# A change to a kernel

A Trainium2 kernel in raw Bass. Each change is traced through the code before it is run; then its result is given, and at the end why.

## The inputs

From the reference program:

~~~python
kernel_name = 'mk_cond_seq_d2_seqx_r4_04b5e0'
~~~

The reference program's inputs, by name, type and shape:

~~~text
x: float32 [2, 1024, 256]
cond_1024: float32 [2, 256]
mask_BxS_bk1: bool [2, 1024]
L0_cond_qkv_w: float32 [768, 256]
L0_cond_qkv_b: float32 [768]
L0_cond_proj_w: float32 [256, 256]
L0_cond_proj_b: float32 [256]
L0_cond_fc1_w: float32 [1024, 256]
L0_cond_fc1_b: float32 [1024]
L0_cond_fc2_w: float32 [256, 1024]
L0_cond_fc2_b: float32 [256]
L0_cond_ada_w: float32 [1536, 256]
L0_cond_ada_b: float32 [1536]
L1_cond_ln_g: float32 [256]
L1_cond_ln_b: float32 [256]
L1_cond_Wg: float32 [256, 256]
L1_cond_bg: float32 [256]
L1_cond_Wb: float32 [256, 256]
L1_cond_bb: float32 [256]
L1_cond_Wqkv: float32 [768, 256]
L1_cond_bqkv: float32 [768]
L1_cond_Wp: float32 [256, 256]
L1_cond_bp: float32 [256]
L1_cond_W1: float32 [1024, 256]
L1_cond_b1: float32 [1024]
L1_cond_W2: float32 [256, 1024]
L1_cond_b2: float32 [256]
~~~

## The kernel

This version passes the check below. Parts that the changes do not touch are left out, as marked.

~~~python
# ... lines 1 to 4 stand in the diff
from concourse import mybir
ALU = mybir.AluOpType
ACT = mybir.ActivationFunctionType
AX = mybir.AxisListType
F32 = mybir.dt.float32
BF16 = mybir.dt.bfloat16
U8 = mybir.dt.uint8
P = 128
B, N, C = 2, 1024, 256
H, HD = 16, 16
MLP = 4 * C
TT = N // P
CC = C // P
HG = 4
GROUPS = H // HG
QW = 512
QH = N // QW
TQ = QW // P
KT = N // P
ITEMS = GROUPS * QH
STEPS = ITEMS * KT
FC = MLP // P
TB = 4
BW = N // TB
LAYERS = 2
UNITS = LAYERS * B
EPS = (1e-6, 1e-5)
GELU_SCALE = (2.0 / math.pi) ** 0.5
GELU_CUBE = 0.044715
MASKED = -float(2 ** 30)
PARTS_Q = (0, 0, 0, 1, 1, 2)
PARTS_K = (0, 1, 2, 0, 1, 0)
ROW_MASK = len(PARTS_Q) * HD
ROW_MAX = ROW_MASK + 1
ROWS = ROW_MAX + 3
NA, NM, NJ = 2, 3, 2
LEAD = 12
VW = HD + 1
CW = 32
SLOTS = 3
COLS = dict(qk0=0, qk1=4, fc1=8, mod=16, lng=28, lnb=30)
NCOLS = 32
ROWV = ("v0", "v1", "proj0", "proj1", "fc2", "gate_msa", "gate_mlp", "gamma", "beta", "ln_g", "ln_b")
def schedule():
    plan = []
    def norm(u, k):
# ... lines 51 to 59 stand in the diff
        if u >= B:
            return [x for th in range(2) for x in (*half(th), [("stats", u, 1, th)] + [("fin", u, t) for t in range(4 * th, 4 * th + 4)])]
        n = norm(u, 1)
# ... lines 63 to 72 stand in the diff
        u, i, m = step // STEPS, step // KT % ITEMS, 4 * (step % KT) + k
        if u >= UNITS:
            return []
        return [("smax", u, i, m)] + ([("neg", u, i)] if m == 4 * KT - 1 else [])
# ... lines 77 to 90 stand in the diff
            if k % 2:
                plan += side.pop(0) if side else []
        plan += max_rows(step - 2)
    for steps in side:
        plan += steps
# ... lines 96 to 101 stand in the diff
        for i in range(ITEMS):
            for s in range(KT):
                step = u * STEPS + i * KT + s + LEAD
                extra = list(side.pop(0)) if side else []
                if i == ITEMS - 1 and s > 0 and not last:
                    extra.append(("v", u + 1, s - 1))
                if i == 0 and s == 0 and u > 0:
                    extra.append(("v", u, KT - 1))
                if s == 1 and u * ITEMS + i > 0:
                    extra.append(("oT", *divmod(u * ITEMS + i - 1, ITEMS)))
# ... lines 112 to 127 stand in the diff
                    plan.append(("load", u, 3))
                if (i, s) == (4, 7 if u else 1) and not last:
                    plan.append(("load", u + 1, 0))
                if (i, s) == (6, 1) and not last:
                    plan.append(("load", u + 1, 1))
        assert not side, len(side)
    plan += [("pv", u, ITEMS - 1, KT - 1), ("evac", u, ITEMS - 1), ("oT", u, ITEMS - 1)]
    for steps in end[3:]:
        plan += steps
    return plan
def taker(e):
    kind = e[0]
    if kind in ("mod", "rows", "v", "oT", "proj", "fc2"):
        return "dve"
    if kind == "qk":
        return "dve" if e[1] // B == 0 and e[2] < 4 else "act"
# ... lines 144 to 149 stand in the diff
    order = []
    for e in plan:
        if (w := taker(e)) is not None:
# ... lines 153 to 166 stand in the diff
        seen[e[0]] = seen.get(e[0], 0) + 1
        counts[e] = seen[e[0]]
    scratch = nc.dram_tensor("qk_parts", (2, 2, 3, C, N), BF16, kind="Internal").ap()
    mask_rows = nc.dram_tensor("mask_rows", (3, 2, N), BF16, kind="Internal").ap()
    with ExitStack() as ctx:
# ... lines 172 to 175 left out
        def sem(name):
            return ctx.enter_context(nc.semaphore(name))
        xs = sb("xs", [P, B * TT, C])
        xn = sb("xn", [P, 4, C])
        stat = sb("stat", [P, TT, 6])
        mv = sb("mv", [P, TT, 2])
        rstd = sb("rstd", [P, 2, TT])
        power = sb("power", [P, TT])
        hT = sb("hT", [P, CC, N])
        qf = sb("qf", [P, 2, 512])
        parts = sb("parts", [P, 2, 3, 512], BF16)
        qs = [sb(f"qs{i}", [P, HG, N], BF16) for i in range(SLOTS)]
        ks = [sb(f"ks{i}", [P, HG, N], BF16) for i in range(SLOTS)]
# ... lines 189 to 194 left out
        oraw = sb("oraw", [P, 2, QW])
# ... lines 196 to 198 left out
        tmp = sb("tmp", [P, 2, C])
        ge = sb("ge", [P, FC, BW])
        gi = sb("gi", [P, 2, 2, BW])
        wqkv = [sb(f"wqkv{i}", [P, CC, 3 * C]) for i in range(LAYERS)]
        wproj = [sb(f"wproj{i}", [P, CC, C]) for i in range(LAYERS)]
        wfc1 = sb("wfc1", [P, CC, MLP])
        wfc2 = sb("wfc2", [P, FC, C])
        col = sb("col", [P, NCOLS])
        row = sb("row", [P, len(ROWV), C])
        gate = sb("gate", [P, B, 4, C])
        gbias = sb("gbias", [P, B, 2, C])
        modc = sb("modc", [P, 12, B])
        l1c = sb("l1c", [P, 4, B])
        cs = sb("cs", [P, CC, B])
        sig = sb("sig", [P, 2, CC, B])
        sc = sb("sc", [P, CC, B])
        vq = sb("vq", [P, B, N], BF16)
        idf = sb("idf", [P, P])
        idb = sb("idb", [P, P], BF16)
        wada = prob[:, :, :, :].rearrange("p a h q -> p (a h q)")[:, 0:CC * 6 * C].rearrange("p (k n) -> p k n", k=CC)
        gef = ge[:, :, :].rearrange("p f t -> p (f t)")
        wg = gef[:, 0:512].rearrange("p (k n) -> p k n", k=CC)
# ... lines 221 to 243 stand in the diff
        s_modc = sem("s_modc")
        s_rows = sem("s_rows")
        job_full = sem("job_full")
        job_act = sem("job_act")
        job_dve = sem("job_dve")
        job_out = {"act": job_act, "dve": job_dve}
        dve_self = sem("dve_self")
        pool_self = sem("pool_self")
        stats_done = sem("stats_done")
# ... lines 253 to 259 stand in the diff
        exp_done = sem("exp_done")
        pv_done = sem("pv_done")
        acc_out = sem("acc_out")
        mx_full = sem("mx_full")
# ... lines 264 to 274 left out
        def slot(u, g):
            return (u * GROUPS + g) % SLOTS
        def loads(u, g):
            return (u * GROUPS + g) // SLOTS + 1
        def item(u, i):
            return u * ITEMS + i
        def wait_bank(eng, e):
            n = jobs[e][0]
            if n >= NJ:
                _, w, c = jobs[order[n - NJ]]
                eng.wait_ge(job_out[w], c)
            return J[n % NJ]
        def job_ready(eng, e):
            eng.wait_ge(job_full, jobs[e][0] + 1)
            return J[jobs[e][0] % NJ]
        def job_taken(eng, e):
            _, w, c = jobs[e]
            eng.wait_ge(job_out[w], c)
# ... lines 293 to 310 stand in the diff
                side, cc, th = j // 4, j // 2 % 2, j % 2
                dst = scratch[u % 2, side, :, cc * P:(cc + 1) * P, th * 512:(th + 1) * 512]
                sp.dma_start(dst.rearrange("r c n -> c r n"), parts[:, (n - 1) % 2, :, :]).then_inc(stored[(n - 1) % 2], 16)
            def load_group(u, g):
                s = slot(u, g)
                jn = counts[("qk", u, 5 if g < 2 else 7)]
# ... lines 317 to 322 stand in the diff
                    sp.wait_ge(mx_full, counts[("smax", pu, 2 * pg + 1, 31)])
                rows_h = slice(g * HG * HD, (g + 1) * HG * HD)
                for dst, side, which in ((qs[s], 0, PARTS_Q), (ks[s], 1, PARTS_K)):
                    for r, part in enumerate(which):
                        sp.dma_start(dst[r * HD:(r + 1) * HD, :, :],
                                     scratch[u % 2, side, part, rows_h, :].rearrange("(h d) n -> d h n", d=HD)).then_inc(loaded[s], 16)
                kind = u if u < B else 2
                for side, dst in enumerate((qs[s], ks[s])):
                    sp.dma_start(dst[ROW_MASK:ROW_MASK + 1, :, :],
                                 mask_rows[kind:kind + 1, side:side + 1, :].to_broadcast([1, HG, N])).then_inc(loaded[s], 16)
            def put_max(u, i):
                e = ("mrow", u, i)
                job_taken(sp, e)
                s, qh = slot(u, i // 2), i % 2
                k = item(u, i) % 2
                for part in range(3):
                    sp.dma_start(qs[s][ROW_MAX + part:ROW_MAX + part + 1, :, qh * QW:(qh + 1) * QW],
# ... lines 340 to 347 stand in the diff
                elif e[0] == "mrow":
                    put_max(e[1], e[2])
                elif e[0] == "fin":
                    _, u, t = e
                    sp.wait_ge(fin_x, counts[e])
                    sp.dma_start(out[u % B, t * P:(t + 1) * P, :], xn[:, t % 4, :]).then_inc(s_out[t % 4], 16)
                elif e[0] == "load":
                    load_group(e[1], e[2])
            for k in range(4):
# ... lines 357 to 367 stand in the diff
                                       start=(k == 0), stop=(k == CC - 1))
                mm.then_inc(job_full, 1)
            def rows_(b, n):
                bank_ = wait_bank(pe, ("rows", b, n))
                w, v = ((wada[:, :, 2 * C:3 * C], scB), (wada[:, :, 5 * C:6 * C], scB), (wg, cB), (wb, cB))[n]
                for k in range(CC):
                    mm = pe.matmul(bank_[:, 0:C], v[:, k, b, :], w[:, k, :], start=(k == 0), stop=(k == CC - 1))
                mm.then_inc(job_full, 1)
            def lnT(e):
                _, u, k, th, cc = e
                bank_ = wait_bank(pe, e)
                pe.wait_ge(xn_done, 4 * counts[("xn", u, k, th)])
                for t in range(4):
                    mm = pe.transpose(bank_[:, t * P:(t + 1) * P], xn[:, t, cc * P:(cc + 1) * P], idf[:, :])
                mm.then_inc(job_full, 1)
            def qk(e):
                _, u, j = e
                side, cc, th = j // 4, j // 2 % 2, j % 2
                bank_ = wait_bank(pe, e)
                pe.wait_ge(s_w[f"qkv{u // B}"], 16)
                job_taken(pe, ("lnT", u, 0, th, CC - 1))
                for k in range(CC):
                    mm = pe.matmul(bank_[:, :], wqkv[u // B][:, k, side * C + cc * P:side * C + (cc + 1) * P],
                                   hT[:, k, th * 512:(th + 1) * 512], start=(k == 0), stop=(k == CC - 1))
                mm.then_inc(job_full, 1)
# ... lines 393 to 430 left out
            def pv(e):
# ... lines 432 to 436 left out
                if s == 0:
                    if item(u, i) > 0:
                        pe.wait_ge(acc_out, item(u, i))
                    else:
                        pe.wait_ge(s_acc, 1)
# ... lines 442 to 452 left out
            def opT(e):
                _, u, th, cc = e
# ... lines 455 to 459 left out
            def proj(e):
                _, u, t = e
                bank_ = wait_bank(pe, e)
                pe.wait_ge(s_w[f"proj{u // B}"], 16)
                job_taken(pe, ("opT", u, t // 4, CC - 1))
                for k in range(CC):
                    mm = pe.matmul(bank_[:, 0:C], oT[:, k, t * P:(t + 1) * P], wproj[u // B][:, k, :],
                                   start=(k == 0), stop=(k == CC - 1))
                mm.then_inc(job_full, 1)
            def fc1(e):
                _, u, tb, f2 = e
                bank_ = wait_bank(pe, e)
                pe.wait_ge(s_w["fc1"], 16)
                job_taken(pe, ("lnT", u, 1, tb // 2, CC - 1))
                for f in range(2):
                    for k in range(CC):
                        c0 = (2 * f2 + f) * P
                        mm = pe.matmul(bank_[:, f * BW:(f + 1) * BW], wfc1[:, k, c0:c0 + P], hT[:, k, tb * BW:(tb + 1) * BW],
                                       start=(k == 0), stop=(k == CC - 1))
                mm.then_inc(job_full, 1)
            def fc2(e):
                _, u, tb, t = e
                bank_ = wait_bank(pe, e)
                pe.wait_ge(s_w["fc2"], 16)
                pe.wait_ge(gelu_done, counts[("gelu", u, tb, FC // 2 - 1)])
                for f in range(FC):
                    mm = pe.matmul(bank_[:, 0:C], ge[:, f, t * P:(t + 1) * P], wfc2[:, f, :], start=(f == 0), stop=(f == FC - 1))
                mm.then_inc(job_full, 1)
            pe.wait_ge(s_id, 2)
# ... lines 489 to 495 stand in the diff
                    does[e[0]](e)
        @block.scalar
# ... lines 498 to 512 stand in the diff
                    a, b_ = l1c[:, cc, u % B:u % B + 1], l1c[:, 2 + cc, u % B:u % B + 1]
                bank_ = job_ready(act, e)
                act.activation(hT[:, cc, th * 512:(th + 1) * 512], bank_[:, :], ACT.Identity, bias=b_, scale=a).then_inc(job_act, 1)
            def qk(e):
                _, u, j = e
                n = counts[e]
                side, cc = j // 4, j // 2 % 2
# ... lines 520 to 526 stand in the diff
                bank_ = job_ready(act, e)
                if k >= 2:
                    act.wait_ge(mrow_in[k % 2], 48 * (k // 2))
                act.activation(mrow[:, k % 2, :], bank_[0:3 * HG, :], ACT.Identity).then_inc(job_act, 1)
            def st(e):
                _, u, i, s, h = e
                n = counts[e]
# ... lines 534 to 538 left out
            def evac(e):
                n = item(e[1], e[2])
                act.wait_ge(pv_done, KT * (n + 1))
                if n >= 2:
                    job_taken(act, ("oT", *divmod(n - 2, ITEMS)))
                act.activation(oraw[:, n % 2, :], acc[:, :], ACT.Identity).then_inc(acc_out, 1)
            def opT(e):
                _, u, th, cc = e
                bank_ = job_ready(act, e)
                act.activation(oT[:, cc, th * 512:(th + 1) * 512], bank_[:, :], ACT.Identity).then_inc(job_act, 1)
            def fc1(e):
                _, u, tb, f2 = e
# ... lines 551 to 553 left out
                if tb > 0:
                    act.wait_ge(job_full, jobs[("fc2", u, tb - 1, 1)][0] + 1)
# ... lines 556 to 558 left out
                for k in range(2):
                    b_ = col[:, COLS["fc1"] + 2 * f2 + k:COLS["fc1"] + 2 * f2 + k + 1]
                    act.activation(gi[:, (n - 1) % 2, k, :], bank_[:, k * BW:(k + 1) * BW], ACT.Square, bias=b_)
                    i = act.activation(ge[:, 2 * f2 + k, :], bank_[:, k * BW:(k + 1) * BW], ACT.Identity, bias=b_)
                i.then_inc(job_act, 1)
            def tanh(e):
                n = counts[e]
# ... lines 566 to 568 left out
            does = dict(lnT=lnT, mrow=mrow_, st=st, evac=evac, opT=opT, fc1=fc1, tanh=tanh)
            for e in plan:
                if e[0] in does:
                    does[e[0]](e)
                elif e[0] == "qk" and taker(e) == "act":
                    qk(e)
        @block.vector
        def _(dve):
            own = [0]
            def link(ins):
                own[0] += 1
# ... lines 580 to 614 stand in the diff
                if n < 2:
                    link(dve.tensor_tensor(gbias[:, b, n, :], gate[:, b, n, :], R[("proj0", "fc2")[n]], ALU.mult))
                if n == 1:
                    link(dve.tensor_scalar(gate[:, b, n, :], gate[:, b, n, :], 0.5, None, ALU.mult))
                if n == 3:
                    link(dve.tensor_tensor(tmp[:, 0, :], gate[:, b, 2, :], R["ln_b"], ALU.mult))
                    link(dve.tensor_tensor(gate[:, b, 3, :], gate[:, b, 3, :], tmp[:, 0, :], ALU.add))
                    i = dve.tensor_tensor(gate[:, b, 2, :], gate[:, b, 2, :], R["ln_g"], ALU.mult)
                    link(i)
                    if b == B - 1:
                        dve.memset(rec[:, :, :, :], 0.0).then_inc(s_rows, 1)
            def stats(e):
# ... lines 627 to 633 stand in the diff
                for t in range(4 * th, 4 * th + 4):
                    i = dve.bn_aggr(mv[:, t, :], stat[:, t, :])
                i.then_inc(stats_done, 1)
                dve.wait_ge(stats_done, counts[e])
            def xn_(e):
                _, u, k, th = e
                dve.wait_ge(rstd_done, counts[("stats", u, k, th)])
                n = counts[e]
                if n > 1:
                    prev = [p for p in plan[:plan.index(e)] if p[0] == "lnT"][-1]
                    dve.wait_ge(job_full, jobs[prev][0] + 1)
                if th == 0 and (before := sum(p[0] == "fin" for p in plan[:plan.index(e)])):
                    for k4 in range(4):
                        dve.wait_ge(s_out[k4], 16 * before // 4)
                for t in range(4):
                    tt = 4 * th + t
                    dve.tensor_scalar(xn[:, t, :], xs[:, (u % B) * TT + tt, :], mv[:, tt, 0:1], rstd[:, 1, tt:tt + 1],
                                      ALU.subtract, ALU.mult).then_inc(xn_done, 1)
            def qk(e):
                _, u, j = e
                n = counts[e]
                cc, th = j // 2 % 2, j % 2
# ... lines 656 to 664 stand in the diff
                if u > 0:
                    dve.wait_ge(pv_done, counts[("pv", u - 1, ITEMS - 1, t)])
                dve.tensor_tensor(va[:, t, :, 0:HD], bank_[:, 0:C].rearrange("p (h d) -> p h d", h=H),
                                  R[f"v{u // B}"].rearrange("p (h d) -> p h d", h=H), ALU.add).then_inc(job_dve, 1)
            def smax(e):
                _, u, i, m = e
                n = counts[e]
                dve.wait_ge(mx_full, n)
                dve.tensor_reduce(mx[:, item(u, i) % 2, m // 2, m % 2:m % 2 + 1], M[(n - 1) % NM][:, :], AX.X, ALU.max).then_inc(mx_out, 1)
            def neg(e):
                k = item(e[1], e[2])
                dve.wait_ge(mx_out, counts[("smax", e[1], e[2], 31)])
# ... lines 677 to 680 left out
            def oT_(e):
                _, u, i = e
                k = item(u, i)
                bank_ = job_ready(dve, e)
                o = bank_[:, :].rearrange("p (t h w) -> p t h w", t=TQ, w=CW)
                r = rec[:, k % 2, :, :]
                link(dve.reciprocal(r, o[:, :, :, HD]))
# ... lines 688 to 690 left out
                if i < 2 and u > 0:
                    dve.wait_ge(job_full, jobs[("opT", u - 1, i, CC - 1)][0] + 1)
                dst = otok[:, qh * TQ:(qh + 1) * TQ, g * HG * HD:(g + 1) * HG * HD].rearrange("p t (h d) -> p t h d", h=HG)
                dve.tensor_tensor(dst, o[:, :, :, 0:HD], r.rearrange("p t (h o) -> p t h o", o=1).to_broadcast([P, TQ, HG, HD]),
                                  ALU.mult).then_inc(job_dve, 1)
            def residual(e, t, k):
# ... lines 697 to 699 left out
                if k == 0 or t == 0:
                    dve.wait_ge(biased, counts[("bias_in", u, k)])
                if u < B:
                    link(dve.tensor_tensor(tmp[:, t % 2, :], bank_[:, 0:C], gate[:, u % B, k, :], ALU.mult))
                    dve.tensor_tensor(xt, tmp[:, t % 2, :], xt, ALU.add).then_inc(job_dve, 1)
                else:
                    dve.tensor_tensor(xt, bank_[:, 0:C], xt, ALU.add).then_inc(job_dve, 1)
                if t % 4 == 3:
                    dve.wait_ge(job_dve, jobs[e][2])
            def gelu(e):
                _, u, tb, f2 = e
                n = counts[e]
                dve.wait_ge(tanh_done, n)
                y = ge[:, 2 * f2:2 * f2 + 2, :]
                dve.scalar_tensor_tensor(out=y, in0=gi[:, (n - 1) % 2, :, :], scalar=1.0, in1=y, op0=ALU.add,
                                         op1=ALU.mult).then_inc(gelu_done, 1)
            def fin(e):
# ... lines 717 to 719 left out
                n = counts[e]
                if t % 4 == 0:
                    dve.wait_ge(rstd_done, counts[("stats", u, 1, t // 4)])
# ... lines 723 to 725 left out
                link(dve.tensor_scalar(xn[:, k, :], xs[:, b * TT + t, :], mv[:, t, 0:1], rstd[:, 1, t:t + 1], ALU.subtract, ALU.mult))
                link(dve.tensor_tensor(xn[:, k, :], xn[:, k, :], gate[:, b, 2, :], ALU.mult))
                link(dve.tensor_tensor(xn[:, k, :], xn[:, k, :], gate[:, b, 3, :], ALU.add))
                dve.tensor_tensor(xn[:, k, :], xn[:, k, :], xs[:, b * TT + t, :], ALU.add).then_inc(fin_x, 1)
# ... lines 730 to 746 stand in the diff
            def link(ins):
                own[0] += 1
                ins.then_inc(pool_self, 1)
                pool.wait_ge(pool_self, own[0])
            link(pool.memset(idf[:, :], 0.0))
            pool.affine_select(out=idf[:, :], in_=idf[:, :], compare_op=ALU.not_equal, fill=1.0, base=0,
                               pattern=[[-1, P]], channel_multiplier=1).then_inc(s_id, 1)
# ... lines 754 to 763 stand in the diff
                ts = slice(4 * th, 4 * th + 4)
                pool.wait_ge(stats_done, counts[e])
                pool.wait_ge(s_const, 1)
                readers = [p for p in plan[:plan.index(e)] if p[0] == "fin" or p[0] == "xn" and p[3] == th]
                if readers and readers[-1][0] == "xn":
                    pool.wait_ge(xn_done, 4 * counts[readers[-1]])
                elif readers:
# ... lines 771 to 777 stand in the diff
                if n > 2:
                    pool.wait_ge(stored[k], 16 * ((n - 1) // 2))
                f = qf[:, k, :]
# ... lines 781 to 787 stand in the diff
                pool.wait_ge(neg_done, n + 1)
                if n >= 2:
                    pool.wait_ge(job_full, jobs[("mrow", *divmod(n - 2, ITEMS))][0] + 1)
                f = negm[:, k, :]
                link(pool.tensor_scalar(mpart[:, k, 0, :], f, 1.0, 0.0, ALU.mult, ALU.add))
                link(pool.tensor_tensor(f, f, mpart[:, k, 0, :], ALU.subtract))
                link(pool.tensor_scalar(mpart[:, k, 1, :], f, 1.0, 0.0, ALU.mult, ALU.add))
                pool.tensor_tensor(mpart[:, k, 2, :], f, mpart[:, k, 1, :], ALU.subtract).then_inc(mpart_done, 1)
            def bias_in(e):
                _, u, k = e
                pool.wait_ge(xn_done, 4 * counts[("xn", u, k, 1)])
                if u == 0 and k == 0:
                    pool.wait_ge(s_rows, 1)
                bias = gbias[:, u % B, k, :] if u < B else row[:, ROWV.index("proj1"), :]
                for t in range(TT):
                    xt = xs[:, (u % B) * TT + t, :]
                    i = pool.tensor_tensor(xt, xt, bias, ALU.add)
                i.then_inc(biased, 1)
            def fc1(e):
                _, u, tb, f2 = e
                n = counts[e]
                g = gi[:, (n - 1) % 2, :, :]
# ... lines 810 to 819 stand in the diff
    from concourse.bass_utils import run_bass_kernel_spmd
    a = {n: np.asarray(v) for n, v in inputs.items()}
    def t(w):
        return np.ascontiguousarray(w.T)
    def chunks(v):
        return v.reshape(-1, P).T
    w1 = a["L1_cond_Wqkv"].reshape(C, 3, C).transpose(1, 0, 2).reshape(3 * C, C)
    b1 = a["L1_cond_bqkv"].reshape(C, 3).T.reshape(3 * C)
    b0, ada = a["L0_cond_qkv_b"], a["L0_cond_ada_b"].reshape(6, C)
    cols = np.concatenate([
        chunks(b0[:2 * C]), chunks(b1[:2 * C]), chunks(a["L0_cond_fc1_b"]),
        chunks(ada[0]), chunks(ada[1]), chunks(ada[3]), chunks(ada[4]), chunks(a["L1_cond_bg"]), chunks(a["L1_cond_bb"]),
        chunks(a["L1_cond_ln_g"]), chunks(a["L1_cond_ln_b"])], axis=1)
    rows = np.stack([b0[2 * C:], b1[2 * C:], a["L0_cond_proj_b"], a["L1_cond_bp"], a["L0_cond_fc2_b"], ada[2], ada[5],
                     a["L1_cond_bg"], a["L1_cond_bb"], a["L1_cond_ln_g"], a["L1_cond_ln_b"]])
    arrays = {
        "x": a["x"], "cT": t(a["cond_1024"]), "mask": a["mask_BxS_bk1"],
        "adaT": t(a["L0_cond_ada_w"]), "WgT": t(a["L1_cond_Wg"]), "WbT": t(a["L1_cond_Wb"]),
        "qkvT0": t(a["L0_cond_qkv_w"]), "qkvT1": t(w1), "projT0": t(a["L0_cond_proj_w"]), "projT1": t(a["L1_cond_Wp"]),
        "fc1T": t(a["L0_cond_fc1_w"]), "fc2T": t(a["L0_cond_fc2_w"]), "cols": cols, "rows": rows,
# ... lines 840 to 842 left out
    args = [nc.dram_tensor(n, v.shape, mybir.dt.from_np(v.dtype), kind="ExternalInput").ap() for n, v in arrays.items()]
    args.append(nc.dram_tensor("out_0", (B, N, C), F32, kind="ExternalOutput").ap())
# ... lines 845 to 847 left out
~~~

## The check

Each version is built for the chip and then run in the instruction-level simulator with its race detector on. The run must end, and the outputs must be finite and agree with the reference within bounds. A version can fail by a data race, a semaphore race, a deadlock, NaN or inf, wrong values, a read of memory that it has not written, or a refusal by the build. The simulator fills memory that was never written with NaN and refuses most reads of bytes that still belong to an earlier tile. The race detector takes semaphore waits and drains, with what follows from them, as order. Queue order serves between TensorE's matmuls and transposes, except in the row-tile case below; on another engine it does not order a compute instruction's write after an earlier compute instruction's read, whatever the distance. It also counts as data races, when nothing orders them, two engines on one PSUM bank and 32-partition quadrant, reads included; two matmuls from different row tiles of one tiling mode into one bank and quadrant; and two Pool instructions in which different Q7 cores both read or both write the same 16 partitions, the cores being counted from each operand's start partition. A wait on an engine's compute instruction covers its earlier compute instructions. Most reads of SBUF or PSUM bytes last written under another tensor's name are refused, padding included.

## Change 1, to the kernel above

~~~diff
--- before.py
+++ after.py
@@ -1,4 +1,3 @@
-import itertools
 import math
 from contextlib import ExitStack
 import concourse.bass as bass
@@ -51,9 +50,7 @@
         return [[("stats", u, k, 0)], [("stats", u, k, 1)],
                 *[[("xn", u, k, th)] + [("lnT", u, k, th, cc) for cc in range(CC)] for th in range(2)]]
     def before(u):
-        steps = [*norm(u, 0), *[[("qk", u, j), ("qk", u, j + 1)] for j in (0, 4, 2, 6)]]
-        steps[-1].append(("bias_in", u, 0))
-        return steps
+        return [*norm(u, 0), *[[("qk", u, j), ("qk", u, j + 4)] for j in range(4)], [("bias_in", u, 0)]]
     def after(u):
         def half(th):
             return [[("opT", u, th, cc) for cc in range(CC)], [("proj", u, t) for t in range(4 * th, 4 * th + 4)]]
@@ -63,10 +60,10 @@
         steps = [*half(0), n[0], *half(1), *n[1:]]
         steps[-1].append(("bias_in", u, 1))
         for tb in range(TB):
-            f = [[("fc1", u, tb, k)] for k in range(4)]
-            g = [[("tanh", u, tb, k)] for k in range(4)]
-            o = [[("gelu", u, tb, k)] for k in range(4)]
-            steps += [f[0] + f[1], g[0] + g[1], o[0] + o[1] + f[2] + f[3], g[2] + g[3], o[2] + o[3],
+            f = [("fc1", u, tb, k) for k in range(4)]
+            g = [("tanh", u, tb, k) for k in range(4)]
+            o = [("gelu", u, tb, k) for k in range(4)]
+            steps += [[f[0]], [g[0], f[1]], [o[0], g[1]], [f[2], o[1]], [g[2], f[3]], [o[2], g[3]], [o[3]],
                       [("fc2", u, tb, 0), ("fc2", u, tb, 1)]]
         return steps
     def maxima(step, k):
@@ -77,14 +74,12 @@
     def max_rows(step):
         u, i = step // STEPS, step // KT % ITEMS
         return [("mrow", u, i)] if step % KT == KT - 1 and 0 <= u < UNITS else []
-    plan += [("mod",)]
     first = before(0)
-    for steps in first[:6]:
-        plan += steps
-    plan.append(("load", 0, 0))
-    side = first[6:] + [[("load", 0, 1)]] + [[("rows", b, k) for k in range(4)] for b in range(B)]
-    side += [[("v", 0, t), ("v", 0, t + 1)] for t in range(0, TT, 2)] + [[("load", 0, 2)]]
-    side = side[:5] + [x for pair in itertools.zip_longest(side[5:], before(1), fillvalue=[]) for x in pair]
+    plan += first[0] + first[1] + [("mod", 0)] + first[2]
+    plan += [("qk", 0, 0), ("qk", 0, 4), *first[3], ("qk", 0, 1), ("qk", 0, 5), ("load", 0, 0), ("load", 0, 1)]
+    plan += [("qk", 0, j) for j in (2, 6)] + [("v", 0, t) for t in range(4)] + [("qk", 0, j) for j in (3, 7)]
+    plan += [("v", 0, t) for t in range(4, TT)] + [("load", 0, 2)]
+    side = [[("mod", 1)], *[[("rows", b, k)] for b in range(B) for k in range(2)]] + [[x] for y in before(1)[:-1] for x in y]
     for step in range(LEAD):
         for k in range(4):
             plan += maxima(step, k)
@@ -96,6 +91,8 @@
     for u in range(UNITS):
         last = u == UNITS - 1
         side = [[], []] + (after(u - 1) if u > 0 else []) + (before(u + 1) if 0 < u < UNITS - 1 else [])
+        if u == 0:
+            side += [[("rows", b, k)] for b in range(B) for k in (2, 3)] + [[("bias_in", b, 0)] for b in range(B)]
         if last:
             end = after(u)
             side += [[]] * (7 * KT + 2 - len(side)) + end[:3]
@@ -112,16 +109,16 @@
                 extra += max_rows(step - 2)
                 for k in range(4):
                     plan += [("st", u, i, s, k)] + maxima(step, k)
-                    if len(extra) > 2:
-                        plan += extra[:len(extra) // 4]
-                        extra = extra[len(extra) // 4:]
-                if u + i + s > 0:
-                    n = u * STEPS + i * KT + s - 1
-                    pu, pi, ps = n // STEPS, n // KT % ITEMS, n % KT
-                    plan.append(("pv", pu, pi, ps))
-                    if ps == KT - 1:
-                        plan.append(("evac", pu, pi))
-                plan += extra
+                    if k == 1 and u + i + s > 0:
+                        n = u * STEPS + i * KT + s - 1
+                        pu, pi, ps = n // STEPS, n // KT % ITEMS, n % KT
+                        plan.append(("pv", pu, pi, ps))
+                        if ps == KT - 1:
+                            plan.append(("evac", pu, pi))
+                    if k > 0:
+                        cut = -(-len(extra) // (4 - k))
+                        plan += extra[:cut]
+                        extra = extra[cut:]
                 if (i, s) == (0, 1) and u > 0:
                     plan.append(("load", u, 2))
                 if (i, s) == (2, 1):
@@ -144,6 +141,8 @@
     if kind in ("lnT", "mrow", "opT", "fc1"):
         return "act"
     return None
+def splitter(e):
+    return "dve" if e[1:] in ((0, 4), (0, 5)) else "pool"
 def build(nc, x, cT, mask, adaT, WgT, WbT, qkvT0, qkvT1, projT0, projT1, fc1T, fc2T, cols, rows, out):
     plan = schedule()
     jobs, taken = {}, {"dve": 0, "act": 0}
@@ -153,14 +152,6 @@
             taken[w] += 1
             jobs[e] = (len(order), w, taken[w])
             order.append(e)
-    def count(kind, *before):
-        n = 0
-        for e in plan:
-            if e[0] == kind:
-                n += 1
-                if e == (kind, *before):
-                    return n
-        raise ValueError((kind, before))
     counts = {}
     seen = {}
     for e in plan:
@@ -221,23 +212,25 @@
         wb = gef[:, 512:1024].rearrange("p (k n) -> p k n", k=CC)
         scB = gef[:, 1024:1536].rearrange("p (k b n) -> p k b n", k=CC, b=B)
         cB = gef[:, 1536:2048].rearrange("p (k b n) -> p k b n", k=CC, b=B)
-        m8 = xn[:, :, :].rearrange("p t c -> p (t c)").bitcast(U8)[:, 0:B * N].rearrange("p (b n) -> p b n", b=B)
-        mk8 = xn[:, :, :].rearrange("p t c -> p (t c)").bitcast(U8)[0:B, B * N:(B + 1) * N]
+        m8 = oraw[:, :, :].rearrange("p t c -> p (t c)").bitcast(U8)[:, 0:B * N].rearrange("p (b n) -> p b n", b=B)
+        mk8 = oraw[:, :, :].rearrange("p t c -> p (t c)").bitcast(U8)[0:B, B * N:(B + 1) * N]
         mk = otok[:, :, :].rearrange("p t c -> p (t c)").bitcast(BF16)[0:3, 0:2 * N].rearrange("p (s n) -> p s n", s=2)
         A = [bank(f"A{i}") for i in range(NA)]
         acc = bank("acc")
         M = [bank(f"M{i}") for i in range(NM)]
         J = [bank(f"J{i}") for i in range(NJ)]
-        s_x = [sem(f"s_x{b}") for b in range(B)]
+        s_x = [[sem(f"s_x{b}{th}") for th in range(2)] for b in range(B)]
         s_cond = sem("s_cond")
         s_small = sem("s_small")
-        s_ada = sem("s_ada")
+        s_row = sem("s_row")
+        s_ada = [sem(f"s_ada{i}") for i in range(2)]
         s_w = {n: sem(f"s_w_{n}") for n in ("qkv0", "qkv1", "proj0", "proj1", "fc1", "fc2")}
         s_id = sem("s_id")
         s_const = sem("s_const")
-        s_ones = sem("s_ones")
+        s_ones = [sem(f"s_ones{i}") for i in range(SLOTS)]
         s_act0 = sem("s_act0")
         s_dve0 = sem("s_dve0")
+        s_mk = sem("s_mk")
         s_mask = sem("s_mask")
         s_acc = sem("s_acc")
         s_mrows = sem("s_mrows")
@@ -253,7 +246,7 @@
         rstd_done = sem("rstd_done")
         xn_done = sem("xn_done")
         biased = sem("biased")
-        parts_done = sem("parts_done")
+        parts_done = [sem(f"parts_done{i}") for i in range(2)]
         stored = [sem(f"stored{i}") for i in range(2)]
         loaded = [sem(f"loaded{i}") for i in range(SLOTS)]
         st_full = sem("st_full")
@@ -293,18 +286,25 @@
         LOADS = 2 * len(PARTS_Q) + 2
         @block.sync
         def _(sp):
-            for b in range(B):
-                if b == 0:
-                    sp.dma_start(wada, adaT.rearrange("(k p) n -> p k n", p=P)).then_inc(s_ada, 16)
-                    sp.dma_start(wg, WgT.rearrange("(k p) n -> p k n", p=P)).then_inc(s_ada, 16)
-                    sp.dma_start(wb, WbT.rearrange("(k p) n -> p k n", p=P)).then_inc(s_ada, 16)
-                sp.dma_start(xs[:, b * TT:(b + 1) * TT, :], x[b].rearrange("(t p) c -> p t c", p=P)).then_inc(s_x[b], 16)
-            for name, dst, src, k in (("qkv0", wqkv[0], qkvT0, CC), ("proj0", wproj[0], projT0, CC), ("fc1", wfc1, fc1T, CC),
-                                      ("fc2", wfc2, fc2T, FC), ("qkv1", wqkv[1], qkvT1, CC), ("proj1", wproj[1], projT1, CC)):
+            def load_x(b, th):
+                sp.dma_start(xs[:, b * TT + 4 * th:b * TT + 4 * th + 4, :],
+                             x[b, th * 512:(th + 1) * 512].rearrange("(t p) c -> p t c", p=P)).then_inc(s_x[b][th], 16)
+            load_x(0, 0)
+            load_x(0, 1)
+            ada = adaT.rearrange("(k p) n -> p k n", p=P)
+            sp.dma_start(wada[:, :, 0:2 * C], ada[:, :, 0:2 * C]).then_inc(s_ada[0], 16)
+            sp.dma_start(wqkv[0][:, :, :], qkvT0.rearrange("(k p) n -> p k n", p=P)).then_inc(s_w["qkv0"], 16)
+            sp.dma_start(wada[:, :, 2 * C:6 * C], ada[:, :, 2 * C:6 * C]).then_inc(s_ada[1], 16)
+            sp.dma_start(wg, WgT.rearrange("(k p) n -> p k n", p=P)).then_inc(s_ada[1], 16)
+            sp.dma_start(wb, WbT.rearrange("(k p) n -> p k n", p=P)).then_inc(s_ada[1], 16)
+            load_x(1, 0)
+            load_x(1, 1)
+            for name, dst, src in (("proj0", wproj[0], projT0), ("fc1", wfc1, fc1T), ("fc2", wfc2, fc2T),
+                                   ("qkv1", wqkv[1], qkvT1), ("proj1", wproj[1], projT1)):
                 sp.dma_start(dst[:, :, :], src.rearrange("(k p) n -> p k n", p=P)).then_inc(s_w[name], 16)
             def store_parts(u, j):
                 n = counts[("qk", u, j)]
-                sp.wait_ge(parts_done, n)
+                sp.wait_ge(parts_done[(n - 1) % 2], (n + 1) // 2)
                 if u >= 2 and j == 0:
                     for g in range(GROUPS):
                         sp.wait_ge(loaded[slot(u - 2, g)], 16 * LOADS * loads(u - 2, g))
@@ -317,6 +317,10 @@
                 for k in range(2):
                     sp.wait_ge(stored[k], 16 * (jn // 2))
                 n = u * GROUPS + g
+                if n == 0:
+                    sp.wait_ge(s_mrows, 16)
+                if n < SLOTS:
+                    sp.wait_ge(s_ones[n], 1)
                 if n >= SLOTS:
                     pu, pg = divmod(n - SLOTS, GROUPS)
                     sp.wait_ge(st_full, counts[("st", pu, 2 * pg + 1, 7, 3)])
@@ -340,8 +344,6 @@
                                  mrow[part * HG:(part + 1) * HG, k, :]).then_inc(mrow_in[k], 16)
             sp.wait_ge(s_mask, 1)
             sp.dma_start(mask_rows, mk).then_inc(s_mrows, 16)
-            sp.wait_ge(s_mrows, 16)
-            sp.wait_ge(s_ones, SLOTS)
             for e in plan:
                 if e[0] == "qk":
                     store_parts(e[1], e[2])
@@ -357,11 +359,13 @@
                 sp.wait_ge(s_out[k], 16 * B * TT // 4)
         @block.tensor
         def _(pe):
-            def mod():
-                pe.wait_ge(s_dve0, 1)
-                pe.wait_ge(s_ada, 48)
-                bank_ = wait_bank(pe, ("mod",))
-                chunks = [(wada, sc, m) for m in (0, 1, 2, 3, 6, 7, 8, 9)] + [(wg, cs, 0), (wg, cs, 1), (wb, cs, 0), (wb, cs, 1)]
+            def mod(part):
+                if part == 0:
+                    pe.wait_ge(s_dve0, 1)
+                pe.wait_ge(s_ada[part], (16, 48)[part])
+                bank_ = wait_bank(pe, ("mod", part))
+                chunks = ([(wada, sc, m) for m in (0, 1, 2, 3)],
+                          [(wada, sc, m) for m in (6, 7, 8, 9)] + [(wg, cs, 0), (wg, cs, 1), (wb, cs, 0), (wb, cs, 1)])[part]
                 for n, (w, v, m) in enumerate(chunks):
                     for k in range(CC):
                         mm = pe.matmul(bank_[:, n * B:(n + 1) * B], w[:, k, m * P:(m + 1) * P], v[:, k, :],
@@ -489,7 +493,7 @@
             does = dict(lnT=lnT, qk=qk, v=v, smax=smax, mrow=mrow_, st=st, pv=pv, oT=oT_, opT=opT, proj=proj, fc1=fc1, fc2=fc2)
             for e in plan:
                 if e[0] == "mod":
-                    mod()
+                    mod(e[1])
                 elif e[0] == "rows":
                     rows_(e[1], e[2])
                 elif e[0] in does:
@@ -498,15 +502,15 @@
         def _(act):
             act.dma_start(cs[:, :, :], cT.rearrange("(k p) b -> p k b", p=P)).then_inc(s_cond, 16)
             act.dma_start(col[:, :], cols).then_inc(s_cond, 16)
-            act.dma_start(row[:, :, :], rows.rearrange("(o r) c -> o r c", o=1).to_broadcast([P, len(ROWV), C])).then_inc(s_small, 16)
             act.dma_start(mk8, mask).then_inc(s_small, 16)
             act.dma_start(m8, mask.rearrange("(o b) n -> o b n", o=1).to_broadcast([P, B, N])).then_inc(s_small, 16)
             act.wait_ge(s_cond, 32)
             act.activation(sig[:, 0, :, :], cs[:, :, :], ACT.Exp, scale=-1.0).then_inc(s_act0, 1)
+            act.dma_start(row[:, :, :], rows.rearrange("(o r) c -> o r c", o=1).to_broadcast([P, len(ROWV), C])).then_inc(s_row, 16)
             def lnT(e):
                 _, u, k, th, cc = e
-                if u == 0 and k == 0:
-                    act.wait_ge(s_modc, 1)
+                if u == 0:
+                    act.wait_ge(s_modc, k + 1)
                 if u < B:
                     a, b_ = modc[:, 4 * k + 2 + cc, u % B:u % B + 1], modc[:, 4 * k + cc, u % B:u % B + 1]
                 else:
@@ -520,7 +524,7 @@
                 c0 = COLS[f"qk{u // B}"] + 2 * side + cc
                 bank_ = job_ready(act, e)
                 if n > 2:
-                    act.wait_ge(parts_done, n - 2)
+                    act.wait_ge(parts_done[(n - 1) % 2], (n - 1) // 2)
                 act.activation(qf[:, (n - 1) % 2, :], bank_[:, :], ACT.Identity, bias=col[:, c0:c0 + 1]).then_inc(job_act, 1)
             def mrow_(e):
                 k = item(e[1], e[2])
@@ -580,35 +584,41 @@
                 ins.then_inc(dve_self, 1)
                 dve.wait_ge(dve_self, own[0])
             R = {n: row[:, k, :] for k, n in enumerate(ROWV)}
+            for s in range(1, SLOTS):
+                dve.memset(ks[s][ROW_MASK:ROWS, :, :], 1.0).then_inc(s_ones[s], 1)
             dve.wait_ge(s_act0, 1)
             link(dve.tensor_scalar(sig[:, 1, :, :], sig[:, 0, :, :], 1.0, None, ALU.add))
             link(dve.reciprocal(sig[:, 0, :, :], sig[:, 1, :, :]))
             link(dve.tensor_tensor(sc[:, :, :], cs[:, :, :], sig[:, 0, :, :], ALU.mult))
             dve.tensor_copy(scB, sc[:, :, :].rearrange("p k (b o) -> p k b o", o=1).to_broadcast([P, CC, B, P]))
             dve.tensor_copy(cB, cs[:, :, :].rearrange("p k (b o) -> p k b o", o=1).to_broadcast([P, CC, B, P])).then_inc(s_dve0, 1)
-            dve.wait_ge(s_small, 48)
-            dve.memset(acc[:, :], 0.0).then_inc(s_acc, 1)
-            link(dve.memset(mk[:, 0, :], 1.0))
-            link(dve.memset(mk[:, 1, :], 0.0))
-            dve.tensor_copy(mk[0:B, 0, :], mk8)
-            dve.tensor_scalar(mk[0:B, 1, :], mk8, -1.0, -MASKED, ALU.add, ALU.mult).then_inc(s_mask, 1)
-            link(dve.tensor_scalar(vq[:, :, :], m8, float(HD) ** -0.5, None, ALU.mult))
-            def mod():
-                bank_ = job_ready(dve, ("mod",))
-                bias = col[:, COLS["mod"]:COLS["mod"] + 12].rearrange("p (n o) -> p n o", o=1).to_broadcast([P, 12, B])
-                own[0] += 0
-                dve.tensor_tensor(modc[:, :, :], bank_[:, 0:12 * B].rearrange("p (n b) -> p n b", b=B), bias, ALU.add).then_inc(job_dve, 1)
-                dve.wait_ge(job_dve, jobs[("mod",)][2])
-                link(dve.tensor_scalar(modc[:, 2:4, :], modc[:, 2:4, :], 1.0, None, ALU.add))
-                link(dve.tensor_scalar(modc[:, 6:8, :], modc[:, 6:8, :], 1.0, None, ALU.add))
-                for cc in range(CC):
-                    g, b_ = (col[:, COLS[n] + cc:COLS[n] + cc + 1] for n in ("lng", "lnb"))
-                    dve.tensor_scalar(l1c[:, cc, :], modc[:, 8 + cc, :], g, None, ALU.mult)
-                    link(dve.tensor_scalar(l1c[:, 2 + cc, :], modc[:, 8 + cc, :], b_, None, ALU.mult))
-                dve.tensor_tensor(l1c[:, 2:4, :], l1c[:, 2:4, :], modc[:, 10:12, :], ALU.add).then_inc(s_modc, 1)
+            def mask_():
+                dve.wait_ge(s_small, 32)
+                link(dve.tensor_scalar(vq[:, :, :], m8, float(HD) ** -0.5, None, ALU.mult))
+                dve.wait_ge(s_mk, 2)
+                dve.tensor_copy(mk[0:B, 0, :], mk8)
+                dve.tensor_scalar(mk[0:B, 1, :], mk8, -1.0, -MASKED, ALU.add, ALU.mult).then_inc(s_mask, 1)
+                dve.memset(acc[:, :], 0.0).then_inc(s_acc, 1)
+            def mod(part):
+                bank_ = job_ready(dve, ("mod", part))
+                m = slice(4 * part, 4 + 8 * part)
+                w = m.stop - m.start
+                bias = col[:, COLS["mod"] + m.start:COLS["mod"] + m.stop].rearrange("p (n o) -> p n o", o=1).to_broadcast([P, w, B])
+                dve.tensor_tensor(modc[:, m, :], bank_[:, 0:w * B].rearrange("p (n b) -> p n b", b=B), bias, ALU.add).then_inc(job_dve, 1)
+                dve.wait_ge(job_dve, jobs[("mod", part)][2])
+                i = dve.tensor_scalar(modc[:, 4 * part + 2:4 * part + 4, :], modc[:, 4 * part + 2:4 * part + 4, :], 1.0, None, ALU.add)
+                if part == 0:
+                    i.then_inc(s_modc, 1)
+                else:
+                    for cc in range(CC):
+                        g, b_ = (col[:, COLS[n] + cc:COLS[n] + cc + 1] for n in ("lng", "lnb"))
+                        dve.tensor_scalar(l1c[:, cc, :], modc[:, 8 + cc, :], g, None, ALU.mult)
+                        link(dve.tensor_scalar(l1c[:, 2 + cc, :], modc[:, 8 + cc, :], b_, None, ALU.mult))
+                    dve.tensor_tensor(l1c[:, 2:4, :], l1c[:, 2:4, :], modc[:, 10:12, :], ALU.add).then_inc(s_modc, 1)
             def rows_(b, n):
                 e = ("rows", b, n)
                 bank_ = job_ready(dve, e)
+                dve.wait_ge(s_row, 16)
                 name = ("gate_msa", "gate_mlp", "gamma", "beta")[n]
                 dve.tensor_tensor(gate[:, b, n, :], bank_[:, 0:C], R[name], ALU.add).then_inc(job_dve, 1)
                 dve.wait_ge(job_dve, jobs[e][2])
@@ -627,7 +637,7 @@
                 _, u, k, th = e
                 b = u % B
                 if k == 0 and u < B:
-                    dve.wait_ge(s_x[b], 16)
+                    dve.wait_ge(s_x[b][th], 16)
                 for t in range(4 * th, 4 * th + 4):
                     i = dve.bn_stats(stat[:, t, :], xs[:, b * TT + t, :])
                 link(i)
@@ -656,9 +666,20 @@
                 c0 = COLS["qk0"] + cc
                 bank_ = job_ready(dve, e)
                 if n > 2:
-                    dve.wait_ge(parts_done, n - 2)
+                    dve.wait_ge(parts_done[(n - 1) % 2], (n - 1) // 2)
                 dve.scalar_tensor_tensor(out=qf[:, (n - 1) % 2, :], in0=bank_[:, :], scalar=col[:, c0:c0 + 1],
                                          in1=vq[:, u, th * 512:(th + 1) * 512], op0=ALU.add, op1=ALU.mult).then_inc(job_dve, 1)
+            def split(e):
+                n = counts[e]
+                k = (n - 1) % 2
+                job_taken(dve, e)
+                if n > 2:
+                    dve.wait_ge(stored[k], 16 * ((n - 1) // 2))
+                f = qf[:, k, :]
+                link(dve.tensor_scalar(parts[:, k, 0, :], f, 1.0, 0.0, ALU.mult, ALU.add))
+                link(dve.tensor_tensor(f, f, parts[:, k, 0, :], ALU.subtract))
+                link(dve.tensor_scalar(parts[:, k, 1, :], f, 1.0, 0.0, ALU.mult, ALU.add))
+                dve.tensor_tensor(parts[:, k, 2, :], f, parts[:, k, 1, :], ALU.subtract).then_inc(parts_done[k], 1)
             def v(e):
                 _, u, t = e
                 bank_ = job_ready(dve, e)
@@ -730,17 +751,22 @@
             does = dict(stats=stats, xn=xn_, v=v, smax=smax, neg=neg, oT=oT_, fin=fin, gelu=gelu)
             for e in plan:
                 if e[0] == "mod":
-                    mod()
+                    mod(e[1])
                 elif e[0] == "rows":
                     rows_(e[1], e[2])
                 elif e[0] == "proj":
                     residual(e, e[2], 0)
                 elif e[0] == "fc2":
                     residual(e, 2 * e[2] + e[3], 1)
-                elif e[0] == "qk" and taker(e) == "dve":
-                    qk(e)
+                elif e[0] == "qk":
+                    if taker(e) == "dve":
+                        qk(e)
+                    if splitter(e) == "dve":
+                        split(e)
                 elif e[0] in does:
                     does[e[0]](e)
+                    if e == ("xn", 0, 0, 0):
+                        mask_()
         @block.gpsimd
         def _(pool):
             own = [0]
@@ -754,10 +780,14 @@
             pool.wait_ge(s_id, 1)
             pool.tensor_copy(idb[:, :], idf[:, :]).then_inc(s_id, 1)
             pool.wait_ge(s_id, 2)
-            for s in range(SLOTS):
-                pool.memset(ks[s][ROW_MASK:ROWS, :, :], 1.0).then_inc(s_ones, 1)
-                pool.wait_ge(s_ones, s + 1)
             pool.memset(power[:, :], -0.5).then_inc(s_const, 1)
+            pool.wait_ge(s_const, 1)
+            pool.memset(mk[:, 0, :], 1.0).then_inc(s_mk, 1)
+            pool.wait_ge(s_mk, 1)
+            pool.memset(mk[:, 1, :], 0.0).then_inc(s_mk, 1)
+            pool.wait_ge(s_mk, 2)
+            pool.memset(ks[0][ROW_MASK:ROWS, :, :], 1.0).then_inc(s_ones[0], 1)
+            pool.wait_ge(s_ones[0], 1)
             link(pool.memset(va[:, :, :, HD:VW], 1.0))
             def stats(e):
                 _, u, k, th = e
@@ -771,7 +801,7 @@
                     pool.wait_ge(fin_x, counts[readers[-1]])
                 link(pool.tensor_scalar(rstd[:, 0, ts], mv[:, ts, 1], EPS[u // B], 1.0, ALU.add, ALU.mult))
                 pool.tensor_tensor(rstd[:, 1, ts], rstd[:, 0, ts], power[:, ts], ALU.pow).then_inc(rstd_done, 1)
-            def qk(e):
+            def split(e):
                 n = counts[e]
                 k = (n - 1) % 2
                 job_taken(pool, e)
@@ -781,7 +811,7 @@
                 link(pool.tensor_scalar(parts[:, k, 0, :], f, 1.0, 0.0, ALU.mult, ALU.add))
                 link(pool.tensor_tensor(f, f, parts[:, k, 0, :], ALU.subtract))
                 link(pool.tensor_scalar(parts[:, k, 1, :], f, 1.0, 0.0, ALU.mult, ALU.add))
-                pool.tensor_tensor(parts[:, k, 2, :], f, parts[:, k, 1, :], ALU.subtract).then_inc(parts_done, 1)
+                pool.tensor_tensor(parts[:, k, 2, :], f, parts[:, k, 1, :], ALU.subtract).then_inc(parts_done[k], 1)
             def neg(e):
                 n = item(e[1], e[2])
                 k = n % 2
@@ -810,10 +840,12 @@
                 job_taken(pool, e)
                 link(pool.tensor_scalar(g, g, GELU_CUBE, 1.0, ALU.mult, ALU.add))
                 pool.tensor_tensor(g, g, ge[:, 2 * f2:2 * f2 + 2, :], ALU.mult).then_inc(cube_done, 1)
-            does = dict(stats=stats, qk=qk, neg=neg, bias_in=bias_in, fc1=fc1)
+            does = dict(stats=stats, neg=neg, bias_in=bias_in, fc1=fc1)
             for e in plan:
                 if e[0] in does:
                     does[e[0]](e)
+                elif e[0] == "qk" and splitter(e) == "pool":
+                    split(e)
 def kernel(**inputs):
     import numpy as np
     import concourse.bacc as bacc
~~~

### Trace

1. The diff, hunk by hunk.
   - `before`, `after`: qk pairs become (j, j+4); each `tb` block has eight side steps.
   - Head of plan: `mod` is split in two; qk and all v(0,t) run ahead of the side list; rows 0/1 go in LEAD, rows 2/3 and `bias_in` in unit 0.
   - Inner loop: `pv` and the extras are placed differently.
   - `splitter`: (0,4) and (0,5) are split on the vector engine.
   - `m8`/`mk8` move from `xn` to `oraw`.
   - Semaphores: `s_x` per half, new `s_row`, `s_mk`, paired `s_ada`, per-slot `s_ones`, paired `parts_done`.
   - sync: loads reordered; `s_mrows`/`s_ones` waits move into `load_group`.
   - scalar: the `row` DMA moves after the Exp and signals `s_row`.
   - vector: `mask_`, `mod(part)`, `split`, `ks[1]`/`ks[2]` memsets.
   - gpsimd: memsets of `mk` and `ks[0]`.

2. `mod`. Part 0 has chunks 0..3, columns 0..511 of `wada`, loaded by the first DMA (`s_ada[0]` 16). Part 1 has m=6..9, columns 768..1279, plus `wg` and `wb`, with `s_ada[1]` 48 for three DMAs. The vector slices are `slice(0,4)` and `slice(4,12)`, with +1 on 2:4 and 6:8. That matches the old numbering. `s_modc` reaches 1, then 2, and lnT waits for `k + 1`. Does `wada` (bytes of `prob`) live long enough? Rows 0/1 stand before the first `st` on TensorE, and the exps follow `st_full`, so it does.

3. Paired `parts_done`. Counts in unit 0 are j=0→1, 4→2, 1→3, 5→4, 2→5, 6→6, 3→7, 7→8. Vector splits are n=2 and 4, both k=1; Pool takes n=6 and 8 there. Can increments from two engines swap? Pool's n=6 needs the scalar qk n=6, which waits `parts_done[1]` ≥ (6-1)//2 = 2, hence after vector n=4. Store n=4 waits ≥ 2, n=6 waits ≥ 3. The semaphore is ordered, and so are `qf` and `parts`.

4. Mask staging. `oraw` has 4096 bytes per partition; `m8` uses 0..2047 and `mk8` 2048..3071. The first `evac` writes `oraw` after `pv`, which waits `s_acc`, raised after the mask reads. Pool's `mk` memsets finish before `dve.wait_ge(s_mk, 2)`. The first load waits `s_mrows` 16, so `otok` is rewritten only after the DMA has read it.

5. `ks` ones. Slots 1 and 2 are set on the vector engine and slot 0 on Pool, starting at partition 96. `sp.wait_ge(s_ones[n], 1)` precedes each slot's first DMA.

6. `row`. Formerly the `row` DMA was one of three behind `dve.wait_ge(s_small, 48)`, which the vector engine passed ahead of everything that used `R`. Now it raises `s_row`, and the wait in `mask_` is `dve.wait_ge(s_small, 32)`, covering only `mk8` and `m8`. The new semaphore has three uses: its declaration, the DMA, and `dve.wait_ge(s_row, 16)` in `rows_`. Does some `R` reader run before `rows_`?

7. The head of plan, on the vector engine: stats, stats, mod 0, xn, `mask_`, qk 0, split 4, xn, qk 1, split 5, qk 2, then `[("v", 0, t) for t in range(4)]`, qk 3, v 4..7. Only then comes side with mod 1 and `("rows", 0, 0)`. So v(0,0) runs before any wait on `s_row`. Its body is `bank_ = job_ready(dve, e)`, a `pv_done` wait only for u > 0, then `tensor_tensor(... R[f"v{u // B}"] ...)`, reading `row[:, 0, :]`. The diff context and the kernel text join with no line between them.

8. Is there an indirect order? `job_ready` follows TensorE, which follows lnT results from the scalar engine, and these come after the scalar engine has issued the DMA. The Trainium skill states that a DMA's data has landed only once its full semaphore count has arrived; issue gives nothing. `s_cond` and `s_small` belong to other DMAs, which the scalar engine issues ahead of the `row` DMA. No path reaches the completion of `row`. In the simulator's timing the data may well be there, but the DMA's write and the vector read are unordered in all eight v(0,t).

9. Loop placement of loads. In unit 1, side is 2 empties, then `after(0)` with 2+1+2+3 = 8 steps and 4×8 = 32, then `before(2)`. Qk pairs sit at indices 2+40+4 = 46..49. One entry is popped per step, and `("load", u + 1, 0)` stands at (4,7), step 39. Before the change `tb` blocks had six steps, so qk (2,0),(2,1) stood at 38 and (2,4),(2,5) at 39, just in time.

10. Now sync meets load(2,0) before any store of unit 2. `jn = counts[("qk", 2, 5)]` = 20, so it waits `stored[k]` ≥ 16·10 = 160, while the stores issued are 16 in all, 128 per semaphore. The remaining stores stand behind this wait on the same queue. Sync hangs for good, midway through unit 1. This is a second certain fault.

11. Remaining places. `rows(1,3)` clears `rec` at unit 0 step 5, before oT(0,0) at i=1, s=1, so no read precedes that write. `bias_in` for both b pops at steps 6 and 7, after `s_rows` is raised. The `after` steps keep each tanh after its fc1 and each gelu after its tanh.

12. Weighing. Two faults hold on every schedule: the unordered read of `row` by v(0,0), during the start of the run, and the hang at load(2,0), about one unit later. The race is met long before the hang. The forecast is a data race between the `row` DMA and the vector engine's v(0,t), with the hang as the rival outcome.

Verdict before the run: it fails with a data race (chance of passing: 2 in 100).

### Result

The version failed with a data race.

~~~text
RaceCondition: Single-core race (core 0)
READ(row) without proper synchronization with prior op WRITE(row) that updates s_row to 16, but this READ only waited on s_row >= 0. The prior op is SDMA packets on HWDGE queue of Activation (qActDynamicHW) engines 0,1,2,3,4,5,6,7,8,9,10,11,12,13,14,15 (#4 on engine 0).
Prior Instruction I-7591 : ACT DMACopy out=[dt.float32@row_set:[[2816, 128], [1, 2816]]] in=[dt.float32@in_rows_set:[[0, 128], [1, 2816]]] queue=qActDynamicHW mode=Copy oob_is_err=True cce_op=AluOpType.bypass single_packet=False ant_dge_precooked=True  update:S[s_row]+=16
Current Instruction I-11365 : DVE TensorTensor wait:S[job_full]>=12 out=[dt.float32@va_set:[[2176, 128], [17, 16], [1, 16]]] in=[dt.float32@J1_set:[[512, 128], [1, 256]], dt.float32@row_set:[[2816, 128], [1, 256]]] op=AluOpType.add  update:S[job_dve]++1
~~~

## Trying a fix

Steps 7 and 8 found this: I-7591 is the scalar queue's `row` DMA, I-11365 an early v(0,t) add, whose only printed wait is `job_full` 12, not `s_row` 16. `v` needs that wait. Step 10's later hang is mended too: load(2,0) must follow qk(2,5).

~~~diff
--- before.py
+++ after.py
@@ -124,5 +124,5 @@
                 if (i, s) == (2, 1):
                     plan.append(("load", u, 3))
-                if (i, s) == (4, 7 if u else 1) and not last:
+                if (i, s) == ((5, 7) if u else (4, 1)) and not last:
                     plan.append(("load", u + 1, 0))
                 if (i, s) == (6, 1) and not last:
@@ -684,4 +684,5 @@
                 _, u, t = e
                 bank_ = job_ready(dve, e)
+                dve.wait_ge(s_row, 16)
                 if u > 0:
                     dve.wait_ge(pv_done, counts[("pv", u - 1, ITEMS - 1, t)])
~~~

Every v add now follows the `row` DMA's full count, and later readers of `row` follow in vector order or through `xn_done`. At (5,7), step 47, all four stores that load(2,0) or load(3,0) needs are queued ahead of it, and `smax` of the next unit starts at step 52, so the sync queue can drain. The risk is a fault in the left-out lines or in the new placement of `pv` and extras; no printed line shows one. Chance of passing: 80 in 100.

The patched version passed the check.

The run confirms that the patched version passes in the simulator; it was not run on a chip. The patch cures the race and keeps the change. No run tested the load hunk alone, so the hang rests on step 10's count. The price is less slack: load(2,0) and load(3,0) move from step 39 to 47, five before the next unit's first `smax`. The `s_row` wait in `rows_` is now redundant and could go.

## Why change 1 failed

The deciding rule is on the Trainium skill's DMA page: a DMA's bytes count as landed only once its full semaphore increment has arrived, here 16 on `s_row`. Before the change, `dve.wait_ge(s_small, 48)` counted the `row` DMA with two others, and the vector engine passed that wait before any use of `R`.

A chip would be exposed too: nothing makes the DMA's data land before the read, so with a late DMA the add reads whatever `row` held before it. How often is not run.

The trace in hindsight. The forecast of a data race was right. Step 7 decided it by listing the vector engine's order, and step 8 closed off the indirect paths. Step 8's remark that in the simulator "the data may well be there" is a guess that no run tests. Step 12 puts the hang "about one unit later", which is too early: `load(2, 0)` stands 12 + 64 + 39 = 115 steps into the loops that follow the early v's, nearly two units of 64 steps. The order of the two faults is unaffected.

Step 10's hang was never reached in the failing run, so it is not run, but its count holds: `("qk", 2, 5)` is number 20, needing 16·10 = 160, while 16 stores give 128 on each semaphore. The patched version places `load(2, 0)` at (5, 7), step 47, in which that qk is issued first.

To carry over. When a DMA is moved from a shared semaphore to its own, list every reader of its buffer in the new issue order on each engine, and check that each one waits for the new semaphore's full count or is ordered after such a wait, be it an earlier one on its own engine or another engine's reached through a semaphore.
